# A change to a kernel

A Trainium2 kernel in raw Bass. Each change is traced through the code before it is run; then its result is given, and at the end why.

## The inputs

The reference program's inputs, by name, type and shape:

~~~text
x: float32 [2500, 256]
src: int32 [80000]
dst: int32 [80000]
L0_gnn_W_l: float32 [256, 256]
L0_gnn_W_r: float32 [256, 256]
L0_gnn_b_r: float32 [256]
L0_mix_Wq: float32 [256, 256]
L0_mix_bq: float32 [256]
L0_mix_Wk: float32 [256, 256]
L0_mix_bk: float32 [256]
L0_mix_Wv: float32 [256, 256]
L0_mix_bv: float32 [256]
L0_mix_Wo: float32 [256, 256]
L0_mix_bo: float32 [256]
L0_mix_W1: float32 [256, 1024]
L0_mix_b1: float32 [1024]
L0_mix_W2: float32 [1024, 256]
L0_mix_b2: float32 [256]
L0_mix_ln1_g: float32 [256]
L0_mix_ln1_b: float32 [256]
L0_mix_ln2_g: float32 [256]
L0_mix_ln2_b: float32 [256]
L0_ffn_attention_mask: float32 [8, 1, 1, 512]
L0_ffn_wr: float32 [256, 1]
L0_ffn_br: float32 [1]
L0_ffn_w1: float32 [256, 1024]
L0_ffn_b1: float32 [1024]
L0_ffn_w2: float32 [1024, 256]
L0_ffn_b2: float32 [256]
~~~

## The kernel

This version passes the check below. Parts that the changes do not touch are left out, as marked.

~~~python
import concourse.bass as bass
from concourse import mybir
from contextlib import ExitStack
P = 128
N = 2500
D = 256
DK = D // P
H = 1024
HK = H // P
HEADS = 8
DH = D // HEADS
HPC = P // DH
E = 80000
NT = -(-N // P)
LAST = N - (NT - 1) * P
ET = E // P
W = 16
WPB = P // W
NW = NT * WPB
HW_ = NW // 2
TPW = 6
KEYS = W * NT
EP = 125
EK = ET // EP
EPS = 1e-5
LO = 2.0 ** 11
KEEP = int(0.5 * N) - 1
ROWS = ["bk", "bv", "bo", "g1", "c1", "b2", "g2", "c2", "bg", "wr", "fb2"]
CW = P + HPC
class Tile:
    def __init__(self, n, j=None):
        self.n, self.j, self.par = n, j, n % 2
        self.i = n if j is None else j * 2 + n
        self.half = n // 2 if j is None else j + n // 2
    def back(self, k):
        return Tile(self.n - k, self.j)
    def real(self):
        return self.j is not None or 0 <= self.n < NT
    def done(self, per=1):
        if self.j is None:
            return per * max(0, min(self.n + 1, NT))
        return self.i * per + per
def steps(eng, total, body):
    for n in range(3):
        body(Tile(n))
    with eng.Fori(0, 8) as j:
        body(Tile(3, j))
        body(Tile(4, j))
    for n in range(19, total):
        body(Tile(n))
def wait(eng, sem, value):
    if not isinstance(value, int) or value > 0:
        eng.wait_ge(sem, value)
def wait_apart(eng, sem, value, met):
    if not isinstance(value, int):
        value = eng.snap(eng.to_reg(value))
    eng.wait_ge(*met)
    eng.wait_ge(sem, value)
class Chain:
    def __init__(self, eng, sem, per, tile=0):
        self.eng, self.sem, self.per, self.base, self.n = eng, sem, per, tile * per, 0
# ... lines 62 to 69 left out
def gps_layer(nc, x, src, dst, w_l, w_r, w_q, w_k, w_v, w_o, w_1, w_2, f_1, f_2, rows, cols, out,
              xq_d, xg_d, w_d):
    f32, f16, i32 = mybir.dt.float32, mybir.dt.float16, mybir.dt.int32
    ALU, ACT = mybir.AluOpType, mybir.ActivationFunctionType
    V, G, A, T = nc.vector, nc.gpsimd, nc.scalar, nc.tensor
    NR = len(ROWS)
    ctx = ExitStack()
    with ctx:
        def sb(name, shape, dt=f32):
            return ctx.enter_context(nc.sbuf_tensor(name, shape, dt))
        def over(held, at, shape, dt=f32):
            size, n = {f32: 4, i32: 4, f16: 2}[dt], 1
            for k in shape[1:]:
                n *= k
            end = at + -(-n * size // 4)
            v = held[0:shape[0], at:end].bitcast(dt)[:, 0:n] if dt != f32 else held[0:shape[0], at:end]
            if len(shape) == 3:
                v = v.rearrange("p (a b) -> p a b", a=shape[1])
            if len(shape) == 4:
                v = v.rearrange("p (a b c) -> p a b c", a=shape[1], b=shape[2])
            return v, end
        def sem(name):
            return ctx.enter_context(nc.semaphore(name))
# ... lines 93 to 96 left out
        yw_m = sb("yw", [P, NT * D])
# ... lines 98 to 105 left out
        rowt = sb("rowt", [P, NR * D + 1])
        colt = sb("colt", [P, DK + 2 * HK])
        ident = sb("ident", [P, P])
        same_head = sb("same_head", [P, P])
        head_of = sb("head_of", [P, HPC])
        before = sb("before", [P, P])
        iota_s = sb("iota_s", [P, P], f16)
        iota_k = sb("iota_k", [P, KEYS], f16)
        one16 = sb("one16", [P, 1], f16)
        ones = sb("ones", [P, P])
        scale_lo = sb("scale_lo", [P, 1])
        minus_half = sb("minus_half", [P, NT])
        win0 = sb("win0", [EP, NW])
        key0 = sb("key0", [HW_, 2])
        joff = sb("joff", [HW_, 2, TPW])
        row = {n: rowt[:, i * D:(i + 1) * D] for i, n in enumerate(ROWS)}
        br = rowt[:, NR * D:NR * D + 1]
        bq, b1c, fb1c = colt[:, 0:DK], colt[:, DK:DK + HK], colt[:, DK + HK:DK + 2 * HK]
        adj_m = sb("adj", [P, NT * P])
        adj = adj_m[:, :].bitcast(f16).rearrange("p (u c d) -> p u c d", u=2, c=NT)
        dlast, at = over(adj_m, 0, [EP, EK, P], i32)
        e_d, at = over(adj_m, at, [HW_, 2, TPW * P], i32)
        e_a, at = over(yw_m, 0, [HW_, 2, TPW * P], i32)
        e_b, at = over(yw_m, at, [HW_, 2, TPW * P], i32)
        e_c, at = over(yw_m, at, [HW_, 2, TPW * P], i32)
        dlastf = sb("dlastf", [EP, EK])
        passed = sb("passed", [EP, EK, NW], f16)
        first = sb("first", [HW_, 2])
        gidx = sb("gidx", [HW_, 2, TPW], i32)
        cov = sb("cov", [HW_, 1])
        covered = sb("covered", [P, 1])
        covered_m1 = sb("covered_m1", [P, 1])
        flag = sb("flag", [P, 1], i32)
        scol = sb("scol", [P, NW * TPW])
        kcol = sb("kcol", [P, NW * TPW])
        blk = sb("blk", [P, 2, 2, WPB * TPW])
        oh_m = sb("oh", [P, TPW * (P + KEYS)])
        oh_s, at = over(oh_m, 0, [P, 2, TPW * P], f16)
        oh_k, at = over(oh_m, at, [P, 2, TPW * KEYS], f16)
        oh_s = oh_s.rearrange("p u (j n) -> p u j n", j=TPW)
        oh_k = oh_k.rearrange("p u (j n) -> p u j n", j=TPW)
        sidx = sb("sidx", [P, 1], i32)
        didx = sb("didx", [P, 1], i32)
        dcol = sb("dcol", [P, 1])
        msg = sb("msg", [P, 2 * D], f16)
        stats = sb("stats", [P, NT, 6])
        mv = sb("mv", [P, NT, 2])
# ... lines 153 to 155 left out
        xs, at = over(hid_m, 0, [P, 2, D])
        lo32, at = over(hid_m, at, [P, D])
        xq, at = over(hid_m, at, [P, 2, 2, D])
        kb, at = over(oh_m, 0, [P, D])
        kmin, at = over(oh_m, at, [P, D])
        kexp, at = over(oh_m, at, [P, D])
        qb, at = over(oh_m, at, [P, D])
        qmin, at = over(oh_m, at, [P, D])
        qexp, at = over(oh_m, at, [P, D])
        kphi, at = over(oh_m, at, [P, 2, D])
        vv, at = over(oh_m, at, [P, 2, DK, P + 1])
        io_m = sb("io", [P, 6 * D])
        wkv, at = over(io_m, 0, [P, DK, 2 * D])
        wq, at = over(io_m, at, [P, DK, D])
        ksum = sb("ksum", [P, DK])
        kvm = sb("kvm", [P, DK, CW])
        qs, at = over(io_m, 0, [P, 2, D])
        xts, at = over(io_m, at, [P, 2, D])
        xin, at = over(io_m, at, [P, 2, D])
# ... lines 175 to 185 left out
        ht, at = over(hid_m, 0, [P, HK, P])
        gt, at = over(hid_m, at, [P, HK, P])
# ... lines 188 to 206 left out
        bank = [ctx.enter_context(nc.psum_tensor(f"bank{i}", [P, 512], f32)) for i in range(8)]
        pT, pKV, pQ, pAcc = bank[0:2], bank[2:4], bank[4:6], bank[6:8]
        pW, pG, pX, pN, pH, pY = bank[0:2], bank[2], bank[3], bank[4], bank[5:7], bank[7]
# ... lines 210 to 218 left out
        s_q = [sem(f"s_qload{i}") for i in range(2)]
        s_xt = [sem(f"s_xtload{i}") for i in range(2)]
        s_xi = [sem(f"s_xiload{i}") for i in range(2)]
        CH = NT // 4
        x_t = x[0:(NT - 1) * P, :].rearrange("(c p) f -> p c f", p=P)
        out_t = out[0:(NT - 1) * P, :].rearrange("(c p) f -> p c f", p=P)
        dst_t = dst.rearrange("(t e) -> t e", e=P)
        src_t = src.rearrange("(t e) -> t e", e=P)
        src_c = src.rearrange("(n a) -> n a", a=1)
        dst_c = dst.rearrange("(n a) -> n a", a=1)
        NCONST = 24
        block = ctx.enter_context(nc.Block())
        @block.sync
        def _(sp):
            sp.dma_start(dlast[:, :, :], dst.rearrange("(k p e) -> p k e", p=EP, e=P)).then_inc(s["dst_in"], 16)
            for i in range(4):
                n = min(CH * (i + 1), NT - 1)
                sp.dma_start(xn[:, CH * i:n, :], x_t[:, CH * i:n, :]).then_inc(s_x[i], 16)
            sp.wait_ge(s["pad"], 1)
            sp.dma_start(xn[0:LAST, NT - 1, :], x[N - LAST:N, :]).then_inc(s_x[3], 16)
            for w_sb, w_in in ((wo, w_o), (wl, w_l), (wrr, w_r), (w1, w_1), (w2, w_2), (f1, f_1), (f2, f_2)):
                sp.dma_start(w_sb[:, :, :], w_in.rearrange("(k p) n -> p k n", p=P)).then_inc(s["w_in"], 16)
            def store(st):
                t = st.back(1)
                if t.real():
                    sp.wait_ge(s["qphi"], t.done())
                    sp.dma_start(xq_d[t.i, :, :], xq[:, t.par, :, :].rearrange("p a f -> p (a f)")).then_inc(s_st[t.par], 16)
            steps(sp, NT + 1, store)
            for u in range(2):
                sp.wait_ge(s_st[u], 16 * NT // 2)
            sp.wait_ge(s["flag"], 1)
            fast = sp.value_load(flag[0:1, 0:1], min_val=0, max_val=1)
            with sp.If(fast == 0):
                sp.wait_ge(s["x16"], NT)
                sp.dma_start(xg_d.rearrange("(c p) f -> p c f", p=P), xn16[:, :, :]).then_inc(s["sx"], 16)
                with sp.Fori(0, ET) as e:
                    wait_apart(sp, s["sacc"], e + 1, (s["flag"], 1))
                    sp.dma_start(sidx[:, :], src_c[bass.ds(e * P, P), :]).then_inc(s["ssrc"], 16)
                    sp.dma_start(didx[:, :], dst_c[bass.ds(e * P, P), :]).then_inc(s["sdst"], 16)
            def load(st):
                t = st.back(-1) if st.n >= 0 else st
                def q_of(t):
                    if t.real():
                        wait(sp, s["num"], t.back(2).done())
                        sp.dma_start(qs[:, t.par, :], xq_d[t.i, :, D:2 * D]).then_inc(s_q[t.par], 16)
                if st.j is None and st.n == 0:
                    q_of(st)
                q_of(t)
                if st.real():
                    if st.back(2).real():
                        wait_apart(sp, s["OG"], st.back(2).done(), (s["flag"], 1))
                        wait_apart(sp, s["og"], st.back(2).done(), (s["flag"], 1))
                    sp.dma_start(xts[:, st.par, :], xq_d[st.i, :, 0:D]).then_inc(s_xt[st.par], 16)
                    if st.j is None and st.n == NT - 1:
                        sp.dma_start(xin[0:LAST, st.par, :], x[N - LAST:N, :]).then_inc(s_xi[st.par], 16)
                    else:
                        sp.dma_start(xin[:, st.par, :], x[bass.ds(st.i * P, P), :]).then_inc(s_xi[st.par], 16)
            steps(sp, NT, load)
            sp.wait_ge(s["wtc"], 1)
            sp.dma_start(w_d.rearrange("(c p) -> c p", p=P), wt[:, :]).then_inc(s["wd"], 16)
            sp.wait_ge(s["wd"], 16)
            sp.wait_ge(s["agg"], NT)
            sp.dma_start(wrow, w_d[0:N].partition_broadcast(P)).then_inc(s["wrow"], 16)
            for c in range(NT):
                sp.wait_ge(s["outs"], c + 1)
                if c < NT - 1:
                    sp.dma_start(out_t[:, c, :], xn[:, c, :]).then_inc(s["w_in"], 16)
                else:
                    sp.dma_start(out[N - LAST:N, :], xn[0:LAST, c, :]).then_inc(s["w_in"], 16)
            sp.wait_ge(s["w_in"], 16 * (7 + NT))
        @block.gpsimd
        def _(pool):
            link = Chain(pool, s["const"], NCONST)
            G.iota(win0[:, :], pattern=[[W, NW]], base=0, channel_multiplier=0,
                   allow_small_or_imprecise_dtypes=True).then_inc(s["eset"], 1)
            G.iota(key0[:, :], pattern=[[-KEYS * HW_, 2]], base=0, channel_multiplier=-KEYS,
                   allow_small_or_imprecise_dtypes=True).then_inc(s["eset"], 1)
            G.iota(joff[:, :, :], pattern=[[0, 2], [1, TPW]], base=0, channel_multiplier=0,
                   allow_small_or_imprecise_dtypes=True).then_inc(s["eset"], 1)
            G.memset(one16[:, :], 1.0).then_inc(s["eset"], 1)
            link(G.memset(minus_half[:, :], -0.5))
            link(G.memset(ident[:, :], 0.0))
            link(G.affine_select(out=ident[:, :], in_=ident[:, :], compare_op=ALU.not_equal, fill=1.0, base=0,
                                 pattern=[[-1, P]], channel_multiplier=1))
            for u in range(2):
                link(G.memset(vv[:, u, :, P:P + 1], 1.0))
            pool.wait_ge(s["idx"], 1)
            for h in range(2):
                for j in range(TPW):
                    for buf, tab in ((e_a, src_t), (e_b, dst_t)):
                        G.indirect_dma_start(buf[:, h, j * P:(j + 1) * P], None, tab[:, :],
                                             bass.IndirectOffsetOnAxis(ap=gidx[:, h, j:j + 1], axis=0)
                                             ).then_inc(s["gat"], 16)
            link(G.memset(ones[:, :], 1.0))
            link(G.memset(scale_lo[:, :], LO))
            link(G.iota(iota_s[:, :], pattern=[[1, P]], base=0, channel_multiplier=0,
                        allow_small_or_imprecise_dtypes=True))
            link(G.iota(iota_k[:, :], pattern=[[1, KEYS]], base=0, channel_multiplier=0,
                        allow_small_or_imprecise_dtypes=True))
            link(G.memset(same_head[:, :], 0.0))
            link(G.memset(head_of[:, :], 0.0))
            link(G.memset(before[:, :], 0.0))
            link(G.affine_select(out=before[:, :], in_=before[:, :], compare_op=ALU.is_ge, fill=1.0, base=0,
                                 pattern=[[1, P]], channel_multiplier=-1))
# ... lines 323 to 333 left out
            with pool.Fori(0, NT) as t:
# ... lines 335 to 340 left out
                c16(G.tensor_tensor(lo32[:, :], xt, hi, ALU.subtract), met=(s["var"], 1))
                G.tensor_tensor(lo, lo32[:, :], scale_lo[:, :].broadcast_to([P, D]), ALU.mult).then_inc(s["x16"], 1)
            pool.wait_ge(s["flag"], 1)
            fast = pool.value_load(flag[0:1, 0:1], min_val=0, max_val=1)
# ... lines 345 to 379 left out
        def _(act):
            act.dma_start(wkv[:, :, 0:D], w_k.rearrange("(k p) n -> p k n", p=P)).then_inc(s["wkv_in"], 16)
            act.dma_start(wkv[:, :, D:2 * D], w_v.rearrange("(k p) n -> p k n", p=P)).then_inc(s["wkv_in"], 16)
            act.dma_start(wq[:, :, :], w_q.rearrange("(k p) n -> p k n", p=P)).then_inc(s["wq_in"], 16)
            act.dma_start(colt[:, :], cols).then_inc(s["cols_in"], 16)
            act.dma_start(rowt[:, :], rows.partition_broadcast(P)).then_inc(s["rows_in"], 16)
            act.wait_ge(s["cols_in"], 16)
            def qkv(st):
                if st.real():
                    t = st
                    act.wait_ge(s["xT"], t.done())
                    wait(act, s["Q"], t.back(2).done())
                    if t.j is not None or t.n >= 2:
                        act.wait_ge(s_st[t.par], t.half * 16)
                    A.activation(xq[:, t.par, 0, :], pT[t.par][:, 0:D], ACT.Copy).then_inc(s["xTc"], 1)
                t = st.back(1)
                if t.real():
                    act.wait_ge(s["Q"], t.done())
                    wait(act, s["qphi"], t.back(1).done())
                    for m in range(DK):
                        i = A.activation(qb[:, m * P:(m + 1) * P], pQ[t.par][:, m * P:(m + 1) * P], ACT.Identity,
                                         bias=bq[:, m:m + 1])
                    i.then_inc(s["qb"], 1)
                    act.wait_ge(s["kmin"], t.done())
                    A.activation(kexp[:, :], kmin[:, :], ACT.Exp).then_inc(s["kexp"], 1)
                    act.wait_ge(s["qmin"], t.done())
                    A.activation(qexp[:, :], qmin[:, :], ACT.Exp).then_inc(s["qexp"], 1)
            steps(act, NT + 1, qkv)
            def adj_out(a, w):
                act.wait_ge(s["win"], a.i * WPB + w + 1)
                if w == 0:
                    wait(act, s["num"], a.back(2).done())
                A.activation(adj[:, a.par, :, w * W:(w + 1) * W],
                             pW[w % 2][:, 0:KEYS].rearrange("p (d c) -> p c d", c=NT), ACT.Copy).then_inc(s["Aev"], 1)
            def mix(st):
                a, t1, t2, t3 = st, st.back(1), st.back(2), st.back(3)
                if a.real():
                    adj_out(a, 0)
                if t2.real():
                    act.wait_ge(s["T2"], t2.done())
                    wait(act, s["W1"], t2.back(1).done(2))
                    A.activation(x1t[:, :, :].rearrange("p k q -> p (k q)"), pX[:, 0:D], ACT.Copy).then_inc(s["T2c"], 1)
                if a.real():
                    adj_out(a, 1)
                if t1.real():
                    act.wait_ge(s["T1"], t1.done())
                    wait(act, s["OG"], t1.back(1).done())
                    A.activation(at_t[:, :, :].rearrange("p k q -> p (k q)"), pX[:, :], ACT.Copy).then_inc(s["T1c"], 1)
                if t2.real():
                    wait(act, s["W2"], t2.back(1).done())
                    for m in range(HK):
                        act.wait_ge(s["W1"], t2.i * 2 + m // 4 + 1)
                        i = A.activation(ht[:, m, :], pH[m // 4][:, (m % 4) * P:(m % 4 + 1) * P], ACT.Relu,
                                         bias=b1c[:, m:m + 1])
                        if m % 4 == 3:
                            i.then_inc(s["rel"], 1)
                if a.real():
                    adj_out(a, 2)
                if t3.real():
                    act.wait_ge(s["T3"], t3.done())
                    wait(act, s["F1"], t3.back(1).done(2))
                    A.activation(x2t[:, :, :].rearrange("p k q -> p (k q)"), pX[:, 0:D], ACT.Copy).then_inc(s["T3c"], 1)
                if a.real():
                    adj_out(a, 3)
                    adj_out(a, 4)
                if t3.real():
                    wait(act, s["F2"], t3.back(1).done())
                    for m in range(HK):
                        act.wait_ge(s["F1"], t3.i * 2 + m // 4 + 1)
                        i = A.activation(gt[:, m, :], pH[m // 4][:, (m % 4) * P:(m % 4 + 1) * P],
                                         ACT.Gelu_apprx_tanh, bias=fb1c[:, m:m + 1])
                        if m % 4 == 3:
                            i.then_inc(s["gel"], 1)
                if a.real():
                    for w in (5, 6, 7):
                        adj_out(a, w)
            steps(act, NT + 3, mix)
        @block.vector
        def _(dve):
            link = Chain(dve, s["vset"], 40)
            V.memset(xn[LAST // 32 * 32:P, NT - 1, :], 0.0).then_inc(s["pad"], 1)
            dve.wait_ge(s["dst_in"], 16)
            link(V.tensor_copy(dlastf[:, :], dlast[:, :, P - 1]))
            dve.wait_ge(s["eset"], 4)
            for k in range(EK):
                i = V.tensor_scalar(passed[:, k, :], win0[:, :], dlastf[:, k:k + 1], None, ALU.is_gt)
            i.then_inc(s["epass"], 1)
            dve.wait_ge(s["cnt"], 1)
            link(V.tensor_scalar(first[:, :], pT[0][0:HW_, 0:2], float(ET - TPW), None, ALU.min))
            V.tensor_tensor(gidx[:, :, :], joff[:, :, :], first[:, :].unsqueeze(2).broadcast_to([HW_, 2, TPW]),
                            ALU.add).then_inc(s["idx"], 1)
            for q in range(4):
                dve.wait_ge(s_x[q], 16 if q < 3 else 32)
                for c in range(CH * q, CH * (q + 1)):
                    i = V.bn_stats(stats[:, c, :], xn[:, c, :])
            link(i)
            for c in range(NT):
# ... lines 477 to 481 left out
            def qkv(st):
                if st.real():
# ... lines 484 to 487 left out
                    wait(dve, s["xT"], t.back(2).done())
                    V.tensor_scalar(xs[:, t.par, :], xt, m, r, ALU.subtract, ALU.mult).then_inc(s["xs_ready"], 1)
                    V.tensor_scalar(xt, xt, m, r, ALU.subtract, ALU.mult).then_inc(s["xn_ready"], 1)
                t = st.back(1)
                if t.real():
                    dve.wait_ge(s["KV"], t.done())
                    wait(dve, s["kphi"], t.back(1).done())
                    V.tensor_tensor(kb[:, :], pKV[t.par][:, 0:D], row["bk"], ALU.add).then_inc(s["kc"], 1)
                    wait(dve, s["acc"], t.back(2).done())
                    V.tensor_tensor(vv[:, t.par, :, 0:P], pKV[t.par][:, D:2 * D].rearrange("p (k f) -> p k f", k=DK),
                                    row["bv"].rearrange("p (k f) -> p k f", k=DK), ALU.add).then_inc(s["kvb"], 1)
                    dve.wait_ge(s["kc"], t.done())
                    V.tensor_scalar(kmin[:, :], kb[:, :], 0.0, None, ALU.min).then_inc(s["kmin"], 1)
                    dve.wait_ge(s["qb"], t.done())
                    wait(dve, s["qphi"], t.back(1).done())
                    V.tensor_scalar(qmin[:, :], qb[:, :], 0.0, None, ALU.min).then_inc(s["qmin"], 1)
                    dve.wait_ge(s["kexp"], t.done())
                    V.scalar_tensor_tensor(out=kphi[:, t.par, :], in0=kb[:, :], scalar=0.0, in1=kexp[:, :],
                                           op0=ALU.max, op1=ALU.add).then_inc(s["kphi"], 1)
                    dve.wait_ge(s["qexp"], t.done())
                    if t.j is not None or t.n >= 2:
                        dve.wait_ge(s_st[t.par], t.half * 16)
                    V.scalar_tensor_tensor(out=xq[:, t.par, 1, :], in0=qb[:, :], scalar=0.0, in1=qexp[:, :],
                                           op0=ALU.max, op1=ALU.add).then_inc(s["qphi"], 1)
            steps(dve, NT + 1, qkv)
            dve.wait_ge(s["acc"], NT)
            dve.wait_ge(s["const"], NCONST)
            for k in range(DK):
                V.tensor_tensor(kvm[:, k, 0:P], pAcc[k][:, 0:P], same_head[:, :], ALU.mult)
                i = V.tensor_copy(ksum[:, k:k + 1], pAcc[k][:, P:P + 1])
            link(i)
            for k in range(DK):
                i = V.tensor_scalar(kvm[:, k, P:CW], head_of[:, :], ksum[:, k:k + 1], None, ALU.mult)
            i.then_inc(s["kvm"], 1)
            dve.wait_ge(s["gat"], 16 * 4 * TPW)
            e_f = [e[:, :, :].bitcast(f32) for e in (e_a, e_b, e_c, e_d)]
            link(V.tensor_scalar(e_c[:, :, :], e_a[:, :, :], 7, None, ALU.logical_shift_right))
            link(V.tensor_scalar(e_d[:, :, :], e_a[:, :, :], P - 1, None, ALU.bitwise_and))
            link(V.tensor_copy(e_f[0], e_d[:, :, :]))
            for h in range(2):
                i = V.tensor_scalar(e_f[3][:, h, :], e_b[:, h, :], float(NT), key0[:, h:h + 1], ALU.mult, ALU.add)
            link(i)
            link(V.tensor_tensor(e_f[3], e_f[3], e_c[:, :, :], ALU.add))
            link(V.tensor_scalar(e_f[1], e_f[3], 0.0, None, ALU.is_ge))
            V.scalar_tensor_tensor(out=e_f[2].rearrange("p a b -> p (a b)"),
                                   in0=e_f[3].rearrange("p a b -> p (a b)"), scalar=float(KEYS),
                                   in1=e_f[1].rearrange("p a b -> p (a b)"),
                                   op0=ALU.is_lt, op1=ALU.mult, accum_out=cov[:, :]).then_inc(s["cov"], 1)
            dve.wait_ge(s["tot"], 1)
            link(V.tensor_scalar(covered[:, :], pQ[0][:, 0:1], float(E), None, ALU.is_equal))
            link(V.tensor_scalar(covered_m1[:, :], covered[:, :], -1.0, None, ALU.add))
            V.tensor_copy(flag[:, :], covered[:, :]).then_inc(s["flag"], 1)
            dve.wait_ge(s["etr"], 1)
            for h in range(2):
                o = [c[:, :].rearrange("p (h w j) -> p h j w", h=2, j=TPW)[:, h, :, :] for c in (scol, kcol)]
                V.tensor_copy(o[0], pT[h][:, 0:TPW * HW_].rearrange("p (j w) -> p j w", j=TPW))
                i = V.tensor_scalar(o[1], pKV[h][:, 0:TPW * HW_].rearrange("p (j w) -> p j w", j=TPW),
                                    covered[:, :], covered_m1[:, :], ALU.mult, ALU.add)
            link(i)
            i_last = i
            dve.wait_ge(s["flag"], 1)
            fast = dve.value_load(flag[0:1, 0:1], min_val=0, max_val=1)
            with dve.If(fast == 0):
                V.memset(dcol[:, :], 0.0).then_inc(s["sacc"], 1)
                dve.wait_ge(s["sacc"], 1)
                with dve.Fori(0, ET) as e:
                    dve.wait_ge(s["sdst"], (e + 1) * 16)
                    V.tensor_copy(dcol[:, :], didx[:, :]).then_inc(s["sc"], 1)
                    with dve.Fori(0, NT) as b:
                        n = e * (4 * NT + 1) + b * 4 + 1
                        dve.wait_ge(s["sc"], n)
                        V.tensor_scalar(oh_s[:, 0, 0, :], iota_s[:, :], dcol[:, :], None, ALU.is_equal).then_inc(s["soh"], 1)
                        dve.wait_ge(s["smm"], e * NT + b + 1)
                        ab = acc[:, bass.ds(b, 1), :].rearrange("p a f -> p (a f)")
                        db = dacc[:, bass.ds(b, 1)]
                        V.tensor_tensor(ab, pG[:, 0:D], ab, ALU.add).then_inc(s["sc"], 1)
                        dve.wait_ge(s["sc"], n + 1)
                        V.scalar_tensor_tensor(out=ab, in0=pG[:, D:2 * D], scalar=1 / LO, in1=ab, op0=ALU.mult,
                                               op1=ALU.add).then_inc(s["sc"], 1)
                        V.tensor_tensor(db, pN[:, 0:1], db, ALU.add).then_inc(s["sc"], 1)
                        V.tensor_scalar(dcol[:, :], dcol[:, :], -float(P), None, ALU.add).then_inc(s["sc"], 1)
                    dve.wait_ge(s["sc"], (e + 1) * (4 * NT + 1))
                    V.tensor_copy(dcol[:, :], didx[:, :]).then_inc(s["sacc"], 1)
            def one_hots(a, w):
                if w == 0:
                    bc = Chain(dve, s["blkc"], 1, a.i)
                    for n, c in enumerate((scol, kcol)):
                        i = V.tensor_copy(blk[:, a.par, n, :], c[:, bass.ds(a.i * (WPB * TPW), WPB * TPW)])
                    bc(i)
                if w >= 2 or a.j is not None or a.n > 0:
                    dve.wait_ge(s["win"], a.i * WPB + w - 1)
                for j in range(TPW):
                    q = w * TPW + j
                    V.tensor_scalar(oh_s[:, w % 2, j, :], iota_s[:, :], blk[:, a.par, 0, q:q + 1], None, ALU.is_equal)
                    i = V.tensor_scalar(oh_k[:, w % 2, j, :], iota_k[:, :], blk[:, a.par, 1, q:q + 1], None, ALU.is_equal)
                i.then_inc(s["oh"], 1)
            def heads_and_mean(t):
                lk = Chain(dve, s["atc"], 5, t.i)
                dve.wait_ge(s["num"], t.done())
                state = pN[:, 0:DK * CW].rearrange("p (k c) -> p k c", k=DK)
                V.tensor_tensor(deg[:, 0:1], pN[:, DK * CW:DK * CW + 1], dacc[:, bass.ds(t.i, 1)], ALU.add)
                lk(V.tensor_scalar(den[:, 0, :].rearrange("p (k h) -> p k h", k=DK), state[:, :, P:CW], 1e-6, None,
                                   ALU.add))
                V.tensor_scalar(deg[:, 1:2], deg[:, 0:1], 1.0, None, ALU.max)
                lk(V.reciprocal(den[:, 1, :], den[:, 0, :]))
                lk(V.reciprocal(deg[:, 2:3], deg[:, 1:2]))
                wait(dve, s["T1"], t.back(1).done())
                V.tensor_tensor(at_in[:, 2:4, :].rearrange("p k (h f) -> p k h f", h=HPC),
                                state[:, :, 0:P].rearrange("p k (h f) -> p k h f", h=HPC),
                                den[:, 1, :].rearrange("p (k h) -> p k h", k=DK).unsqueeze(3).broadcast_to(
                                    [P, DK, HPC, DH]), ALU.mult).then_inc(s["att"], 1)
                dve.wait_ge(s["agg"], t.done())
                lk(V.tensor_tensor(agg1[:, :], pG[:, 0:D], acc[:, bass.ds(t.i, 1), :].rearrange("p a f -> p (a f)"),
                                   ALU.add))
                V.scalar_tensor_tensor(out=agg1[:, :], in0=pG[:, D:2 * D], scalar=1 / LO, in1=agg1[:, :],
                                       op0=ALU.mult, op1=ALU.add).then_inc(s["aggr"], 1)
                dve.wait_ge(s["aggr"], t.done())
                lk(V.tensor_scalar(at_in[:, 0:2, :].rearrange("p k f -> p (k f)"), agg1[:, :], deg[:, 2:3], None,
                                   ALU.mult))
            def statistics(lk, n, r, out_sem):
                lk(V.bn_stats(bn[:, n, :], r), met=(s["kvm"], 1))
                lk(V.bn_aggr(mvs[:, n, :], bn[:, n, :]))
                V.tensor_scalar(ves[:, n:n + 1], mvs[:, n, 1:2], EPS, None, ALU.add).then_inc(out_sem, 1)
# ... lines 611 to 621 left out
            def norm1(t):
                dve.wait_ge(s["r1"], t.done())
                wait(dve, s["x1"], t.back(1).done())
                V.tensor_scalar(x1a[:, :], r1[:, :], mvs[:, 0, 0:1], rs[:, 0:1], ALU.subtract, ALU.mult).then_inc(s["x1c"], 1)
# ... lines 626 to 635 left out
            def norm2(t):
                dve.wait_ge(s["r2"], t.done())
                wait(dve, s["x2"], t.back(1).done())
                V.tensor_scalar(z1[:, :], r2[:, :], mvs[:, 1, 0:1], rs[:, 1:2], ALU.subtract, ALU.mult).then_inc(s["z1"], 1)
            def stats3(t):
                lk = Chain(dve, s["ln3c"], 2, t.i)
                dve.wait_ge(s["x2"], t.done())
                statistics(lk, 2, x2[:, :], s["ve3"])
# ... lines 644 to 662 left out
            def mix(st):
                a, t1, t2, t3 = st, st.back(1), st.back(2), st.back(3)
                if t1.real():
                    heads_and_mean(t1)
                if a.real():
                    one_hots(a, 2)
                    one_hots(a, 3)
                if t1.real():
                    after_attention(t1)
                if a.real():
                    one_hots(a, 4)
                if t1.real():
                    norm1(t1)
                if t2.real():
                    after_ff(t2)
                if a.real():
                    one_hots(a, 5)
                if t2.real():
                    norm2(t2)
                if a.real():
                    one_hots(a, 6)
                if t2.real():
                    stats3(t2)
                if a.real():
                    one_hots(a, 7)
                if t2.real():
                    norm3(t2)
                if t3.real():
                    routed(t3)
                b = st.back(-1)
                if b.real():
                    one_hots(b, 0)
                    one_hots(b, 1)
# ... lines 696 to 701 left out
            dve.wait_ge(s["wrow"], 16)
            dve.wait_ge(s["base"], NT)
            rl = Chain(dve, s["rankc"], 5 * NT)
            rl(V.memset(cnt[:, :, :], 0.0))
            for c in range(NT):
# ... lines 707 to 718 left out
                rl(V.tensor_scalar(sel[:, c:c + 1], cnt2[:, 1, c:c + 1], float(KEEP), None, ALU.is_lt))
                V.scalar_tensor_tensor(out=xn[:, c, :], in0=yw[:, c, :], scalar=sel[:, c:c + 1], in1=xn[:, c, :],
                                       op0=ALU.mult, op1=ALU.add).then_inc(s["outs"], 1)
        @block.tensor
        def _(pe):
            pe.wait_ge(s["epass"], 1)
            for h in range(2):
                for k in range(EK):
                    i = T.matmul(pT[0][0:HW_, h:h + 1], passed[:, k, h * HW_:(h + 1) * HW_], one16[0:EP, :],
                                 start=(k == 0), stop=(k == EK - 1))
            i.then_inc(s["cnt"], 1)
            pe.wait_ge(s["idx"], 1)
            pe.wait_ge(s["const"], 5)
            pe.wait_ge(s["wkv_in"], 32)
            pe.wait_ge(s["wq_in"], 16)
# ... lines 734 to 760 left out
                        i = T.matmul(pAcc[k][:, 0:P + 1], kphi[0:r, t.par, k * P:(k + 1) * P], vv[0:r, t.par, k, :],
                                     start=(t.j is None and t.n == 0), stop=(t.j is None and t.n == NT - 1))
                    i.then_inc(s["acc"], 1)
            steps(pe, NT + 2, qkv)
            pe.wait_ge(s["cov"], 1)
            pe.wait_ge(s["const"], NCONST)
            T.matmul(pQ[0][:, 0:1], ones[0:HW_, :], cov[:, :], start=True, stop=True).then_inc(s["tot"], 1)
            for h in range(2):
                for j in range(TPW):
                    for bk, e in ((pT[h], e_a), (pKV[h], e_d)):
                        i = T.transpose(bk[:, j * HW_:(j + 1) * HW_], e[:, h, j * P:(j + 1) * P].bitcast(f32),
                                        ident[0:HW_, 0:HW_])
            i.then_inc(s["etr"], 1)
            pe.wait_ge(s["flag"], 1)
            fast = pe.value_load(flag[0:1, 0:1], min_val=0, max_val=1)
            with pe.If(fast == 0):
                with pe.Fori(0, ET) as e:
                    wait_apart(pe, s["sg"], (e + 1) * 16, (s["flag"], 1))
                    with pe.Fori(0, NT) as b:
                        pe.wait_ge(s["soh"], e * NT + b + 1)
                        T.matmul(pG[:, :], oh_s[:, 0, 0, :], msg[:, :], start=True, stop=True)
                        T.matmul(pN[:, 0:1], oh_s[:, 0, 0, :], one16[:, :], start=True, stop=True).then_inc(s["smm"], 1)
            pe.wait_ge(s["w_in"], 16 * 7)
            pe.wait_ge(s["kvm"], 1)
            pe.wait_ge(s["x16"], NT)
            pe.wait_ge(s["vset"], 14)
            def window(a, w):
                pe.wait_ge(s["oh"], a.i * WPB + w + 1)
                if w >= 2 or a.j is not None or a.n > 0:
                    pe.wait_ge(s["Aev"], a.i * WPB + w - 1)
                for j in range(TPW):
                    i = T.matmul(pW[w % 2][:, 0:KEYS], oh_s[:, w % 2, j, :], oh_k[:, w % 2, j, :],
                                 start=(j == 0), stop=(j == TPW - 1))
                i.then_inc(s["win"], 1)
            def to_hidden(w_sb, xt, out_sem):
                for m in range(HK):
                    for k in range(DK):
                        i = T.matmul(pH[m // 4][:, (m % 4) * P:(m % 4 + 1) * P], w_sb[:, k, m * P:(m + 1) * P],
                                     xt[:, k, :], start=(k == 0), stop=(k == DK - 1))
                    if m % 4 == 3:
                        i.then_inc(out_sem, 1)
            def from_hidden(w_sb, h, in_sem, t, out_sem):
                for m in range(HK):
                    pe.wait_ge(in_sem, t.i * 2 + m // 4 + 1)
                    i = T.matmul(pY[:, 0:D], h[:, m, :], w_sb[:, m, :], start=(m == 0), stop=(m == HK - 1))
                i.then_inc(out_sem, 1)
            def mix(st):
# ... lines 808 to 840 left out
                if t1.real():
                    pe.wait_ge(s["T1c"], t1.done())
                    pe.wait_ge(s_xt[t1.par], (t1.half + 1) * 16)
                    for k in range(DK):
                        T.matmul(pN[:, 0:D], at_t[:, 2 + k, :], wo[:, k, :], start=(k == 0), stop=(k == DK - 1))
# ... lines 846 to 866 left out
                if t3.real():
                    wait(pe, s["y1"], st.back(2).done())
                    wait(pe, s["y2"], t3.back(1).done())
                    from_hidden(f2, gt, s["gel"], t3, s["F2"])
                if a.real():
                    window(a, 7)
                    pe.wait_ge(s["Aev"], a.i * WPB + WPB)
                    wait(pe, s["aggr"], a.back(1).done())
                    for c in range(NT):
                        i = T.matmul(pG[:, :], adj[:, a.par, c, :], xn16[:, c, :], start=(c == 0), stop=(c == NT - 1))
                    i.then_inc(s["agg"], 1)
                    wait(pe, s["og"], a.back(1).done())
                    for c in range(NT):
                        T.matmul(pN[:, DK * CW:DK * CW + 1], adj[:, a.par, c, :], one16[:, :], start=(c == 0),
                                 stop=(c == NT - 1))
                    pe.wait_ge(s_q[a.par], (a.half + 1) * 16)
                    for k in range(DK):
                        i = T.matmul(pN[:, k * CW:(k + 1) * CW], qs[:, a.par, k * P:(k + 1) * P], kvm[:, k, :],
# ... lines 885 to 888 left out
            pe.wait_ge(s["T3c"], NT)
            T.transpose(pX[0:NT, 0:P], wall[:, :], ident[:, :]).then_inc(s["wt"], 1)
def kernel(**inputs):
    import numpy as np
# ... lines 893 to 908 left out
    for name, v in given:
        v = np.ascontiguousarray(v)
        arrays["in_" + name] = v
        args.append(nc.dram_tensor("in_" + name, v.shape, mybir.dt.from_np(v.dtype), kind="ExternalInput").ap())
    args.append(nc.dram_tensor("out_0", (N, D), mybir.dt.float32, kind="ExternalOutput").ap())
    args.append(nc.dram_tensor("xq_d", (NT, P, 2 * D), mybir.dt.float32, kind="Internal").ap())
    args.append(nc.dram_tensor("xg_d", (NT * P, 2 * D), mybir.dt.float16, kind="Internal").ap())
    args.append(nc.dram_tensor("w_d", (NT * P,), mybir.dt.float32, kind="Internal").ap())
# ... lines 917 to 920 left out
~~~

## The check

Each version is built for the chip and then run in the instruction-level simulator with its race detector on. The run must end, and the outputs must be finite and agree with the reference within bounds. A version can fail by a data race, a semaphore race, a deadlock, NaN or inf, wrong values, a read of memory that it has not written, or a refusal by the build. The simulator fills memory that was never written with NaN and refuses most reads of bytes that still belong to an earlier tile. The race detector takes semaphore waits and drains, with what follows from them, as order. Queue order serves between TensorE's matmuls and transposes, except in the row-tile case below; on another engine it does not order a compute instruction's write after an earlier compute instruction's read, whatever the distance. It also counts as data races, when nothing orders them, two engines on one PSUM bank and 32-partition quadrant, reads included; two matmuls from different row tiles of one tiling mode into one bank and quadrant; and two Pool instructions in which different Q7 cores both read or both write the same 16 partitions, the cores being counted from each operand's start partition. A wait on an engine's compute instruction covers its earlier compute instructions. Most reads of SBUF or PSUM bytes last written under another tensor's name are refused, padding included.

## Change 1, to the kernel above

~~~diff
--- before.py
+++ after.py
@@ -14,14 +14,19 @@
 NT = -(-N // P)
 LAST = N - (NT - 1) * P
 ET = E // P
-W = 16
+W = 8
 WPB = P // W
 NW = NT * WPB
-HW_ = NW // 2
-TPW = 6
+WG = 4
+GW = NW // WG
+TPW = 3
+RUN = TPW * P
+ER = 32
 KEYS = W * NT
+PPB = WPB // 2
+TPP = 2 * TPW
 EP = 125
-EK = ET // EP
+EK = E // ER // EP
 EPS = 1e-5
 LO = 2.0 ** 11
 KEEP = int(0.5 * N) - 1
@@ -109,41 +114,37 @@
         same_head = sb("same_head", [P, P])
         head_of = sb("head_of", [P, HPC])
         before = sb("before", [P, P])
-        iota_s = sb("iota_s", [P, P], f16)
-        iota_k = sb("iota_k", [P, KEYS], f16)
+        iota = sb("iota", [P, KEYS, TPP], f16)
         one16 = sb("one16", [P, 1], f16)
         ones = sb("ones", [P, P])
         scale_lo = sb("scale_lo", [P, 1])
         minus_half = sb("minus_half", [P, NT])
-        win0 = sb("win0", [EP, NW])
-        key0 = sb("key0", [HW_, 2])
-        joff = sb("joff", [HW_, 2, TPW])
+        win0 = sb("win0", [EP, NW], f16)
+        key0 = sb("key0", [GW, WG])
         row = {n: rowt[:, i * D:(i + 1) * D] for i, n in enumerate(ROWS)}
         br = rowt[:, NR * D:NR * D + 1]
         bq, b1c, fb1c = colt[:, 0:DK], colt[:, DK:DK + HK], colt[:, DK + HK:DK + 2 * HK]
         adj_m = sb("adj", [P, NT * P])
         adj = adj_m[:, :].bitcast(f16).rearrange("p (u c d) -> p u c d", u=2, c=NT)
-        dlast, at = over(adj_m, 0, [EP, EK, P], i32)
-        e_d, at = over(adj_m, at, [HW_, 2, TPW * P], i32)
-        e_a, at = over(yw_m, 0, [HW_, 2, TPW * P], i32)
-        e_b, at = over(yw_m, at, [HW_, 2, TPW * P], i32)
-        e_c, at = over(yw_m, at, [HW_, 2, TPW * P], i32)
+        dlast, at = over(adj_m, 0, [EP, EK, ER], i32)
+        e_d, at = over(adj_m, at, [GW, WG, RUN], i32)
+        passed, at = over(yw_m, 0, [EP, EK, NW], f16)
+        e_a, at = over(yw_m, 0, [GW, WG, RUN], i32)
+        e_b, at = over(yw_m, at, [GW, WG, RUN], i32)
+        e_c, at = over(yw_m, at, [GW, WG, RUN], i32)
         dlastf = sb("dlastf", [EP, EK])
-        passed = sb("passed", [EP, EK, NW], f16)
-        first = sb("first", [HW_, 2])
-        gidx = sb("gidx", [HW_, 2, TPW], i32)
-        cov = sb("cov", [HW_, 1])
+        gidx = sb("gidx", [GW, WG], i32)
+        cov = sb("cov", [GW, 1])
         covered = sb("covered", [P, 1])
         covered_m1 = sb("covered_m1", [P, 1])
         flag = sb("flag", [P, 1], i32)
-        scol = sb("scol", [P, NW * TPW])
-        kcol = sb("kcol", [P, NW * TPW])
-        blk = sb("blk", [P, 2, 2, WPB * TPW])
-        oh_m = sb("oh", [P, TPW * (P + KEYS)])
-        oh_s, at = over(oh_m, 0, [P, 2, TPW * P], f16)
-        oh_k, at = over(oh_m, at, [P, 2, TPW * KEYS], f16)
-        oh_s = oh_s.rearrange("p u (j n) -> p u j n", j=TPW)
-        oh_k = oh_k.rearrange("p u (j n) -> p u j n", j=TPW)
+        scol = sb("scol", [P, NW * TPW], f16)
+        kcol = sb("kcol", [P, NW * TPW], f16)
+        blk = sb("blk", [P, 2, 2, WPB * TPW], f16)
+        oh_m = sb("oh", [P, 2688])
+        oh_s, at = over(oh_m, 0, [P, 2, P, TPP], f16)
+        oh_k, at = over(oh_m, at, [P, 2, KEYS, TPP], f16)
+        oh_e, _ = over(oh_m, 0, [P, P], f16)
         sidx = sb("sidx", [P, 1], i32)
         didx = sb("didx", [P, 1], i32)
         dcol = sb("dcol", [P, 1])
@@ -222,15 +223,15 @@
         CH = NT // 4
         x_t = x[0:(NT - 1) * P, :].rearrange("(c p) f -> p c f", p=P)
         out_t = out[0:(NT - 1) * P, :].rearrange("(c p) f -> p c f", p=P)
-        dst_t = dst.rearrange("(t e) -> t e", e=P)
-        src_t = src.rearrange("(t e) -> t e", e=P)
+        dst_r = dst.rearrange("(t e) -> t e", e=ER)
+        src_r = src.rearrange("(t e) -> t e", e=ER)
         src_c = src.rearrange("(n a) -> n a", a=1)
         dst_c = dst.rearrange("(n a) -> n a", a=1)
-        NCONST = 24
+        NCONST = 23
         block = ctx.enter_context(nc.Block())
         @block.sync
         def _(sp):
-            sp.dma_start(dlast[:, :, :], dst.rearrange("(k p e) -> p k e", p=EP, e=P)).then_inc(s["dst_in"], 16)
+            sp.dma_start(dlast[:, :, :], dst.rearrange("(p k e) -> p k e", p=EP, e=ER)).then_inc(s["dst_in"], 16)
             for i in range(4):
                 n = min(CH * (i + 1), NT - 1)
                 sp.dma_start(xn[:, CH * i:n, :], x_t[:, CH * i:n, :]).then_inc(s_x[i], 16)
@@ -291,9 +292,7 @@
             link = Chain(pool, s["const"], NCONST)
             G.iota(win0[:, :], pattern=[[W, NW]], base=0, channel_multiplier=0,
                    allow_small_or_imprecise_dtypes=True).then_inc(s["eset"], 1)
-            G.iota(key0[:, :], pattern=[[-KEYS * HW_, 2]], base=0, channel_multiplier=-KEYS,
-                   allow_small_or_imprecise_dtypes=True).then_inc(s["eset"], 1)
-            G.iota(joff[:, :, :], pattern=[[0, 2], [1, TPW]], base=0, channel_multiplier=0,
+            G.iota(key0[:, :], pattern=[[-KEYS * GW, WG]], base=0, channel_multiplier=-KEYS,
                    allow_small_or_imprecise_dtypes=True).then_inc(s["eset"], 1)
             G.memset(one16[:, :], 1.0).then_inc(s["eset"], 1)
             link(G.memset(minus_half[:, :], -0.5))
@@ -303,17 +302,13 @@
             for u in range(2):
                 link(G.memset(vv[:, u, :, P:P + 1], 1.0))
             pool.wait_ge(s["idx"], 1)
-            for h in range(2):
-                for j in range(TPW):
-                    for buf, tab in ((e_a, src_t), (e_b, dst_t)):
-                        G.indirect_dma_start(buf[:, h, j * P:(j + 1) * P], None, tab[:, :],
-                                             bass.IndirectOffsetOnAxis(ap=gidx[:, h, j:j + 1], axis=0)
-                                             ).then_inc(s["gat"], 16)
+            for g in range(WG):
+                for buf, tab in ((e_a, src_r), (e_b, dst_r)):
+                    G.indirect_dma_start(buf[:, g, :], None, tab[:, :],
+                                         bass.IndirectOffsetOnAxis(ap=gidx[:, g:g + 1], axis=0)).then_inc(s["gat"], 16)
             link(G.memset(ones[:, :], 1.0))
             link(G.memset(scale_lo[:, :], LO))
-            link(G.iota(iota_s[:, :], pattern=[[1, P]], base=0, channel_multiplier=0,
-                        allow_small_or_imprecise_dtypes=True))
-            link(G.iota(iota_k[:, :], pattern=[[1, KEYS]], base=0, channel_multiplier=0,
+            link(G.iota(iota[:, :, :], pattern=[[1, KEYS], [0, TPP]], base=0, channel_multiplier=0,
                         allow_small_or_imprecise_dtypes=True))
             link(G.memset(same_head[:, :], 0.0))
             link(G.memset(head_of[:, :], 0.0))
@@ -406,11 +401,11 @@
                     A.activation(qexp[:, :], qmin[:, :], ACT.Exp).then_inc(s["qexp"], 1)
             steps(act, NT + 1, qkv)
             def adj_out(a, w):
-                act.wait_ge(s["win"], a.i * WPB + w + 1)
+                act.wait_ge(s["win"], a.i * PPB + w + 1)
                 if w == 0:
                     wait(act, s["num"], a.back(2).done())
-                A.activation(adj[:, a.par, :, w * W:(w + 1) * W],
-                             pW[w % 2][:, 0:KEYS].rearrange("p (d c) -> p c d", c=NT), ACT.Copy).then_inc(s["Aev"], 1)
+                A.activation(adj[:, a.par, :, w * 2 * W:(w + 1) * 2 * W],
+                             pW[w % 2][:, 0:2 * KEYS].rearrange("p (d c) -> p c d", c=NT), ACT.Copy).then_inc(s["Aev"], 1)
             def mix(st):
                 a, t1, t2, t3 = st, st.back(1), st.back(2), st.back(3)
                 if a.real():
@@ -459,15 +454,13 @@
             link = Chain(dve, s["vset"], 40)
             V.memset(xn[LAST // 32 * 32:P, NT - 1, :], 0.0).then_inc(s["pad"], 1)
             dve.wait_ge(s["dst_in"], 16)
-            link(V.tensor_copy(dlastf[:, :], dlast[:, :, P - 1]))
-            dve.wait_ge(s["eset"], 4)
+            link(V.tensor_copy(dlastf[:, :], dlast[:, :, ER - 1]))
+            dve.wait_ge(s["eset"], 3)
             for k in range(EK):
                 i = V.tensor_scalar(passed[:, k, :], win0[:, :], dlastf[:, k:k + 1], None, ALU.is_gt)
             i.then_inc(s["epass"], 1)
             dve.wait_ge(s["cnt"], 1)
-            link(V.tensor_scalar(first[:, :], pT[0][0:HW_, 0:2], float(ET - TPW), None, ALU.min))
-            V.tensor_tensor(gidx[:, :, :], joff[:, :, :], first[:, :].unsqueeze(2).broadcast_to([HW_, 2, TPW]),
-                            ALU.add).then_inc(s["idx"], 1)
+            V.tensor_scalar(gidx[:, :], pT[0][0:GW, 0:WG], float((E - RUN) // ER), None, ALU.min).then_inc(s["idx"], 1)
             for q in range(4):
                 dve.wait_ge(s_x[q], 16 if q < 3 else 32)
                 for c in range(CH * q, CH * (q + 1)):
@@ -519,13 +512,13 @@
             for k in range(DK):
                 i = V.tensor_scalar(kvm[:, k, P:CW], head_of[:, :], ksum[:, k:k + 1], None, ALU.mult)
             i.then_inc(s["kvm"], 1)
-            dve.wait_ge(s["gat"], 16 * 4 * TPW)
+            dve.wait_ge(s["gat"], 16 * 2 * WG)
             e_f = [e[:, :, :].bitcast(f32) for e in (e_a, e_b, e_c, e_d)]
             link(V.tensor_scalar(e_c[:, :, :], e_a[:, :, :], 7, None, ALU.logical_shift_right))
             link(V.tensor_scalar(e_d[:, :, :], e_a[:, :, :], P - 1, None, ALU.bitwise_and))
             link(V.tensor_copy(e_f[0], e_d[:, :, :]))
-            for h in range(2):
-                i = V.tensor_scalar(e_f[3][:, h, :], e_b[:, h, :], float(NT), key0[:, h:h + 1], ALU.mult, ALU.add)
+            for g in range(WG):
+                i = V.tensor_scalar(e_f[3][:, g, :], e_b[:, g, :], float(NT), key0[:, g:g + 1], ALU.mult, ALU.add)
             link(i)
             link(V.tensor_tensor(e_f[3], e_f[3], e_c[:, :, :], ALU.add))
             link(V.tensor_scalar(e_f[1], e_f[3], 0.0, None, ALU.is_ge))
@@ -539,10 +532,11 @@
             V.tensor_copy(flag[:, :], covered[:, :]).then_inc(s["flag"], 1)
             dve.wait_ge(s["etr"], 1)
             for h in range(2):
-                o = [c[:, :].rearrange("p (h w j) -> p h j w", h=2, j=TPW)[:, h, :, :] for c in (scol, kcol)]
-                V.tensor_copy(o[0], pT[h][:, 0:TPW * HW_].rearrange("p (j w) -> p j w", j=TPW))
-                i = V.tensor_scalar(o[1], pKV[h][:, 0:TPW * HW_].rearrange("p (j w) -> p j w", j=TPW),
-                                    covered[:, :], covered_m1[:, :], ALU.mult, ALU.add)
+                half = slice(h * 2 * GW * TPW, (h + 1) * 2 * GW * TPW)
+                o = [c[:, half].rearrange("p (g w j) -> p g j w", g=2, j=TPW) for c in (scol, kcol)]
+                in_ = [b[h][:, 0:2 * GW * TPW].rearrange("p (g j w) -> p g j w", g=2, j=TPW) for b in (pT, pKV)]
+                V.tensor_copy(o[0], in_[0])
+                i = V.tensor_scalar(o[1], in_[1], covered[:, :], covered_m1[:, :], ALU.mult, ALU.add)
             link(i)
             i_last = i
             dve.wait_ge(s["flag"], 1)
@@ -556,7 +550,7 @@
                     with dve.Fori(0, NT) as b:
                         n = e * (4 * NT + 1) + b * 4 + 1
                         dve.wait_ge(s["sc"], n)
-                        V.tensor_scalar(oh_s[:, 0, 0, :], iota_s[:, :], dcol[:, :], None, ALU.is_equal).then_inc(s["soh"], 1)
+                        V.tensor_scalar(oh_e[:, :], iota[:, 0:P, 0], dcol[:, :], None, ALU.is_equal).then_inc(s["soh"], 1)
                         dve.wait_ge(s["smm"], e * NT + b + 1)
                         ab = acc[:, bass.ds(b, 1), :].rearrange("p a f -> p (a f)")
                         db = dacc[:, bass.ds(b, 1)]
@@ -575,11 +569,10 @@
                         i = V.tensor_copy(blk[:, a.par, n, :], c[:, bass.ds(a.i * (WPB * TPW), WPB * TPW)])
                     bc(i)
                 if w >= 2 or a.j is not None or a.n > 0:
-                    dve.wait_ge(s["win"], a.i * WPB + w - 1)
-                for j in range(TPW):
-                    q = w * TPW + j
-                    V.tensor_scalar(oh_s[:, w % 2, j, :], iota_s[:, :], blk[:, a.par, 0, q:q + 1], None, ALU.is_equal)
-                    i = V.tensor_scalar(oh_k[:, w % 2, j, :], iota_k[:, :], blk[:, a.par, 1, q:q + 1], None, ALU.is_equal)
+                    dve.wait_ge(s["win"], a.i * PPB + w - 1)
+                for c, (oh, n) in enumerate(((oh_s, P), (oh_k, KEYS))):
+                    of_pair = blk[:, a.par, c, w * TPP:(w + 1) * TPP].unsqueeze(1).broadcast_to([P, n, TPP])
+                    i = V.tensor_tensor(oh[:, w % 2, :, :], iota[:, 0:n, :], of_pair, ALU.is_equal)
                 i.then_inc(s["oh"], 1)
             def heads_and_mean(t):
                 lk = Chain(dve, s["atc"], 5, t.i)
@@ -722,9 +715,9 @@
         @block.tensor
         def _(pe):
             pe.wait_ge(s["epass"], 1)
-            for h in range(2):
+            for g in range(WG):
                 for k in range(EK):
-                    i = T.matmul(pT[0][0:HW_, h:h + 1], passed[:, k, h * HW_:(h + 1) * HW_], one16[0:EP, :],
+                    i = T.matmul(pT[0][0:GW, g:g + 1], passed[:, k, g * GW:(g + 1) * GW], one16[0:EP, :],
                                  start=(k == 0), stop=(k == EK - 1))
             i.then_inc(s["cnt"], 1)
             pe.wait_ge(s["idx"], 1)
@@ -764,12 +757,13 @@
             steps(pe, NT + 2, qkv)
             pe.wait_ge(s["cov"], 1)
             pe.wait_ge(s["const"], NCONST)
-            T.matmul(pQ[0][:, 0:1], ones[0:HW_, :], cov[:, :], start=True, stop=True).then_inc(s["tot"], 1)
-            for h in range(2):
+            T.matmul(pQ[0][:, 0:1], ones[0:GW, :], cov[:, :], start=True, stop=True).then_inc(s["tot"], 1)
+            for g in range(WG):
                 for j in range(TPW):
-                    for bk, e in ((pT[h], e_a), (pKV[h], e_d)):
-                        i = T.transpose(bk[:, j * HW_:(j + 1) * HW_], e[:, h, j * P:(j + 1) * P].bitcast(f32),
-                                        ident[0:HW_, 0:HW_])
+                    for bk, e in ((pT[g // 2], e_a), (pKV[g // 2], e_d)):
+                        col = (g % 2 * TPW + j) * GW
+                        i = T.transpose(bk[:, col:col + GW], e[:, g, j * P:(j + 1) * P].bitcast(f32),
+                                        ident[0:GW, 0:GW])
             i.then_inc(s["etr"], 1)
             pe.wait_ge(s["flag"], 1)
             fast = pe.value_load(flag[0:1, 0:1], min_val=0, max_val=1)
@@ -778,19 +772,20 @@
                     wait_apart(pe, s["sg"], (e + 1) * 16, (s["flag"], 1))
                     with pe.Fori(0, NT) as b:
                         pe.wait_ge(s["soh"], e * NT + b + 1)
-                        T.matmul(pG[:, :], oh_s[:, 0, 0, :], msg[:, :], start=True, stop=True)
-                        T.matmul(pN[:, 0:1], oh_s[:, 0, 0, :], one16[:, :], start=True, stop=True).then_inc(s["smm"], 1)
+                        T.matmul(pG[:, :], oh_e[:, :], msg[:, :], start=True, stop=True)
+                        T.matmul(pN[:, 0:1], oh_e[:, :], one16[:, :], start=True, stop=True).then_inc(s["smm"], 1)
             pe.wait_ge(s["w_in"], 16 * 7)
             pe.wait_ge(s["kvm"], 1)
             pe.wait_ge(s["x16"], NT)
             pe.wait_ge(s["vset"], 14)
             def window(a, w):
-                pe.wait_ge(s["oh"], a.i * WPB + w + 1)
+                pe.wait_ge(s["oh"], a.i * PPB + w + 1)
                 if w >= 2 or a.j is not None or a.n > 0:
-                    pe.wait_ge(s["Aev"], a.i * WPB + w - 1)
-                for j in range(TPW):
-                    i = T.matmul(pW[w % 2][:, 0:KEYS], oh_s[:, w % 2, j, :], oh_k[:, w % 2, j, :],
-                                 start=(j == 0), stop=(j == TPW - 1))
+                    pe.wait_ge(s["Aev"], a.i * PPB + w - 1)
+                for h in range(2):
+                    for j in range(TPW):
+                        i = T.matmul(pW[w % 2][:, h * KEYS:(h + 1) * KEYS], oh_s[:, w % 2, :, h * TPW + j],
+                                     oh_k[:, w % 2, :, h * TPW + j], start=(j == 0), stop=(j == TPW - 1))
                 i.then_inc(s["win"], 1)
             def to_hidden(w_sb, xt, out_sem):
                 for m in range(HK):
@@ -870,7 +865,7 @@
                     from_hidden(f2, gt, s["gel"], t3, s["F2"])
                 if a.real():
                     window(a, 7)
-                    pe.wait_ge(s["Aev"], a.i * WPB + WPB)
+                    pe.wait_ge(s["Aev"], a.i * PPB + PPB)
                     wait(pe, s["aggr"], a.back(1).done())
                     for c in range(NT):
                         i = T.matmul(pG[:, :], adj[:, a.par, c, :], xn16[:, c, :], start=(c == 0), stop=(c == NT - 1))
~~~

### Trace

1. The hunks, in order.
   - Constants: W=8, WPB=16, NW=320, WG=4, GW=80, TPW=3, RUN=384, ER=32, KEYS=160, PPB=8, TPP=6, EK=80000/32/125=20.
   - Buffers: one `iota` [P,160,6] f16 replaces two; `win0` becomes f16; `joff` and `first` go; `passed` moves onto `yw_m`; `gidx` is [80,4]; `scol`, `kcol`, `blk` become f16; `oh_m` is re-viewed and `oh_e` added.
   - SP: `dst_r`, `src_r`, NCONST=23, new `dlast` layout.
   - Pool: two early iotas, 8 gathers, one fewer `const` link.
   - ACT: `adj_out` works on pairs, 320 columns of `pW`.
   - DVE: `eset` 3, `gidx` in one instruction, `gat` 128, 4-D copies, pair one-hots.
   - PE: four count groups in `pT[0]`, transposes into `pT`/`pKV`, `oh_e`, a two-half `window`, `Aev` by PPB.

2. Overlays, in words. `adj_m` holds 20\*128 = 2560; `dlast` takes 20\*32 = 640 and `e_d` 4\*384 = 1536, ending at 2176. `yw_m` holds 5120; `e_a`, `e_b`, `e_c` end at 4608, and `passed` takes 20\*320/2 = 3200. In `oh_m`, `oh_s` takes 768 and `oh_k` 960, ending at 1728; the older views end at 1536+512+516 = 2564, under 2688. All fit.

3. Can a gather overwrite `passed` while PE reads it? DVE increments `epass`; PE waits on it and increments `cnt` at its last matmul; DVE waits `cnt` before `gidx` and increments `idx`; Pool executes `pool.wait_ge(s["idx"], 1)` before the first gather. The views share the name `yw`. `e_d` replaces words beyond `dlast`, so that pair does not overlap at all.

4. Early counts. `eset` has three increments left (win0, key0, one16) and DVE waits 3. One `const` link went, so 24-1 = 23 matches NCONST. The links up to `vv` are untouched: 1+1+1+2 = 5, which PE's `wait_ge(s["const"], 5)` needs. `gat` gets 4\*2\*16 = 128 = `16 * 2 * WG`.

5. Does f16 break `win0`? Its largest value is 8\*319 = 2552, a multiple of 8, where f16 spacing is 2. `iota` stops at 159. Both are exact.

6. Count matmuls: `passed` [125,80] against `one16` [125,1], 20 per group, into column g of `pT[0]`. Each `start` clears the bank's written-bits, but the Trainium skill's PSUM page says only bits are cleared, not data. Group g is finished before group g+1 starts, so the four columns survive. The result is the number of 32-edge rows ending below the window. The clamp is (80000-384)/32 = 2488, and 2488+12 = 2500 rows, the end of the array.

7. Gather operand: `buf[:, g, :]` is 384 long while `tab` has rows of 32. If the index scales by the row and the run follows the destination, the clamp keeps it inside DRAM. The Trainium skill does not say how the call treats a destination row longer than the table row; this stays a builder risk.

8. Does the removed `link(...first...)` upset `vset`? PE still executes `pe.wait_ge(s["vset"], 14)`. Printed links now: dlastf 1; bn_stats 1; ksum 1; e_c, e_d, e_f[0], key, add, is_ge 6; covered and covered_m1 2; scol/kcol 1. That makes 12, against 13 before. The lines after `for c in range(NT):` are left out. The passing code shows that they, with anything else unseen before this point, hold at least one link. With exactly one, the new total is 13 and PE hangs; with two, it is 14 and the wait is met by the scol/kcol link. The statistics there need bn_aggr, the addition of EPS and a power, and dependent DVE steps need a wait between them, so two links are natural, but fusing or moving the power leaves one. The printed lines do not settle it.

9. Keys. `key0` is -160\*(80g+p), so key = dst\*20 + src/128 - 160\*window, within 0..159 inside a window. Outside keys stay under about 51200 in size, below f16's limit; rounding above 2048 cannot bring one into 0..159. An edge is counted in `cov` only by its own window. About 256 edges plus at most 31 leading ones must fit in 384; otherwise `covered` is 0 and kcol becomes -1, with the slow loop doing the sum.

10. Transposes: col = (g%2\*3+j)\*80, last 5\*80+80 = 480, below 512. Reading `(g j w)` and writing `(g w j)` puts window g\*80+w, slice j at column 3\*(g\*80+w)+j; half h begins at 480h. `blk` for tile a takes 48 columns from 48a, i.e. 16 windows. Tile 19 ends at 960 = NW\*TPW.

11. One-hots: pair w takes columns 6w..6w+5; w=7 ends at 48. `tensor_tensor` has two SBUF inputs, both from partition 0, so no quadrant hazard. Trips: a=0, w=0 has no `win` wait, and w=2 waits 1, so buffer 0's first pair is consumed. At a=10, w=0 it waits 79, pair 78, the last user of parity 0. At a=19, w=7 it waits 158. Each pair increments `oh` and `win` once, 160 in all.

12. `window`: six matmuls, half 0 in columns 0..159 and half 1 in 160..319, one bank. Half 1's `start` comes after half 0's last matmul, and PE writes in order. Operands have a 6-element step, which dim 0 does not involve. `Aev` waits a.i\*8+w-1: at a=0, w=2, one evacuation, that of the same bank. `adj_out` reads d=16, c=20 and writes columns 16w..16w+15, ending at 128 for w=7. The aggregate waits `a.i * PPB + PPB`, eight evacuations.

13. Slow path: `oh_e` shares its first words with `oh_s`, both under `oh`. DVE writes after the `sc` waits, which follow `smm`, and PE reads after `soh`. The pair one-hots follow the If on DVE, whose last iteration waited `smm`.

14. Weighing: buffers, order, banks, values and the pair counts close. The riskiest new access is the 384-long gather over `passed`, ordered by `pool.wait_ge(s["idx"], 1)`. Two doubts remain: whether 14 `vset` increments still exist, and the builder's treatment of that gather. A hang at the `vset` wait would be the first failure, but it needs an unseen count of exactly one. The forecast is a narrow pass.

Verdict before the run: it passes the check (chance of passing: 57 in 100).

### Result

The version deadlocked.

~~~text
DeadlockException: Deadlock detected!
simulate(): machine quiescent with 41 timeline(s) still parked — deadlock:
  core 0 I-143: parked on SemWait { wait: SyncWait { sync_type: semaphore, id: 146, ant_name: Some("s_num"), wait_mode: sem_ge_imm, wait_value: Some(1), wait_reg: None }, receive_overhead_ns: 0 }
  core 0 I-1482: parked on SemWait { wait: SyncWait { sync_type: semaphore, id: 143, ant_name: Some("s_win"), wait_mode: sem_ge_imm, wait_value: Some(1), wait_reg: None }, receive_overhead_ns: 7 }
  core 0 I-2757: parked on SemWait { wait: SyncWait { sync_type: semaphore, id: 108, ant_name: Some("s_vset"), wait_mode: sem_ge_imm, wait_value: Some(14), wait_reg: None }, receive_overhead_ns: 12 }
[cut]
~~~

## Trying a fix

Step 8 found this fault: I-2757 is parked on `s_vset` at 14, while the lost `first` link leaves 13; I-1482 (`s_win` 1) and I-143 (`s_num` 1) wait behind it. The repair must lower PE's wait to 13, the scol/kcol link. The message is cut.

~~~diff
--- before.py
+++ after.py
@@ -778,5 +778,5 @@
             pe.wait_ge(s["kvm"], 1)
             pe.wait_ge(s["x16"], NT)
-            pe.wait_ge(s["vset"], 14)
+            pe.wait_ge(s["vset"], 13)
             def window(a, w):
                 pe.wait_ge(s["oh"], a.i * PPB + w + 1)
~~~

The earlier version met a wait of 14, one link went, and 14 is now out of reach, so the total is 13. The wait still covers the last DVE reads of `pT` and `pKV` before `mix` writes those banks. The pair one-hots, the two-half windows and the `adj_out` columns may not have been exercised to the end, so wrong values or a race there could still show; their counts and orders close in the trace. Chance of passing: 88 in 100.

The patched version passed the check.

The passing run confirms that 13 increments of `vset` are reached; with the deadlock at 14 and the 12 printed links, it puts exactly one link in the left-out lines before this point. It also shows that no second fault showed behind the hang; the patched version was not run on a chip. The patch cures the fault: it adds no order and gives up no overlap and no part of the change. The printed lines show no other literal wait on `vset` to mend. The doubts in the forecast about pair one-hots, two-half windows and `adj_out` columns did not come true.

## Why change 1 failed

The rule comes from the code and the runs: a wait above the increments that can happen is never met. Before the change, the deleted `first` link supplied one of the 14 increments that the literal needed. A chip would hang too (not run); the Trainium skill's page on debugging hangs lists unsatisfiable semaphore waits as a cause.

The trace in hindsight. Step 8 found the right line, counted the printed links correctly, and said that one unseen link hangs PE. It then preferred two because "dependent DVE steps need a wait between them, so two links are natural", a guess about lines that were not printed.

The printed code pointed the other way. PE reuses the banks of `pT` and `pKV` as `pW`, `pG` and `pX`, and the `vset` wait stands before that reuse in `mix`, so its number is naturally the total through the scol/kcol link that reads those banks. Two unseen links would make the old total 15, and the old wait of 14 would stop at covered_m1, one short. This is a strong hint and not a proof, because `window` also waits on `oh`, which DVE first increments after those reads. The edit also lowered NCONST from 24 to 23 for a removed Pool link, while the 14 stayed although a DVE link went.

Step 14 then ranked this below a pass. Its second doubt, the 384-long gather, is also in the patched version, so it did not fail in the simulator.

To carry over. When a change deletes an instruction that increments a counted semaphore, check that every literal wait that counted it drops with it, or that another increment takes its place. If part of the count is hidden, ask which producer the old literal was meant to cover and test the candidate totals against that.
